# Rescheduling a fused pre-norm attention and top-1 expert block: start-up PSUM banks, layernorm and scaling slots, and tail PE work

A Trainium2 kernel in raw Bass, reviewed for correctness before it was run.

## The reference

~~~python
import numpy as np
import jax
import jax.numpy as jnp
def _softmax(x, axis=-1):
    return jax.nn.softmax(x, axis=axis)
def _gelu(x):
    return jax.nn.gelu(x, approximate=True)
def _silu(x):
    return jax.nn.silu(x)
def _sigmoid(x):
    return jax.nn.sigmoid(x)
def _layernorm(x, axis=-1, eps=1e-05):
    m = jnp.mean(x, axis=axis, keepdims=True)
    v = jnp.var(x, axis=axis, keepdims=True)
    return (x - m) / jnp.sqrt(v + eps)
def _scatter_add(tgt, idx, src, axis=0):
    return tgt.at[idx].add(src)
def _segment_sum(src, seg, n):
    return jax.ops.segment_sum(src, seg, n)
kernel_name = 'mk_seq_preln_d1_jaxref_r8_a2981b'
def setup_inputs(seed: int=0):
    np.random.seed(seed)
    _w = jnp.asarray
    def _L0_attn_setup():
        import jax, jax.numpy as jnp
        import numpy as np
        D_K, D_MODEL, NUM_HEADS = (64, 128, 16)
        def _xavier(key, shape):
            fan_in, fan_out = (shape[-2], shape[-1])
            limit = float(np.sqrt(6.0 / (fan_in + fan_out)))
            return jax.random.uniform(key, shape, jnp.float32, -limit, limit)
        key = jax.random.key(seed)
        kx, kq, kk, kv, ko = jax.random.split(key, 5)
        x = jax.random.normal(kx, (2, 256, D_MODEL), dtype=jnp.float32)
        w_q = _xavier(kq, (NUM_HEADS, D_MODEL, D_K))
        w_k = _xavier(kk, (NUM_HEADS, D_MODEL, D_K))
        w_v = _xavier(kv, (NUM_HEADS, D_MODEL, D_K))
        w_o = _xavier(ko, (NUM_HEADS * D_K, D_MODEL))
        return {'x': x, 'w_q': w_q, 'w_k': w_k, 'w_v': w_v, 'w_o': w_o}
    _L0_attn_in = _L0_attn_setup()
    def _L0_ffn_setup():
        import math
        import jax, jax.numpy as jnp
        import numpy as np
        B, S, D, F, E = (8, 256, 128, 512, 8)
        CAPACITY_FACTOR = 1.0
        key = jax.random.key(seed)
        k1, k2, k3, k4 = jax.random.split(key, 4)
        x = jax.random.normal(k1, (B, S, D), dtype=jnp.float32)
        Wr = jax.random.normal(k2, (D, E), dtype=jnp.float32) * (1.0 / math.sqrt(D))
        W1 = jax.random.normal(k3, (E, D, F), dtype=jnp.float32) * (1.0 / math.sqrt(D))
        W2 = jax.random.normal(k4, (E, F, D), dtype=jnp.float32) * (1.0 / math.sqrt(F))
        return {'x': x, 'Wr': Wr, 'W1': W1, 'W2': W2}
    _L0_ffn_in = _L0_ffn_setup()
    _d = {'L0_attn_x': _L0_attn_in['x'], 'L0_attn_w_q': _L0_attn_in['w_q'], 'L0_attn_w_k': _L0_attn_in['w_k'], 'L0_attn_w_v': _L0_attn_in['w_v'], 'L0_attn_w_o': _L0_attn_in['w_o'], 'L0_ffn_Wr': _L0_ffn_in['Wr'], 'L0_ffn_W1': _L0_ffn_in['W1'], 'L0_ffn_W2': _L0_ffn_in['W2']}
    _x0 = _d['L0_attn_x']
    _d['L0_attn_x'] = jax.random.normal(jax.random.fold_in(jax.random.key(seed), 1), (4, 1024, 128), dtype=_x0.dtype)
    del _x0
    return _d
def reference(L0_attn_x, L0_attn_w_q, L0_attn_w_k, L0_attn_w_v, L0_attn_w_o, L0_ffn_Wr, L0_ffn_W1, L0_ffn_W2):
    def _L0_attn_ref(x, w_q, w_k, w_v, w_o):
        import jax, jax.numpy as jnp
        import numpy as np
        D_K, D_MODEL, NUM_HEADS = (64, 128, 16)
        def _xavier(key, shape):
            fan_in, fan_out = (shape[-2], shape[-1])
            limit = float(np.sqrt(6.0 / (fan_in + fan_out)))
            return jax.random.uniform(key, shape, jnp.float32, -limit, limit)
        scale = 1.0 / jnp.sqrt(jnp.asarray(D_K, dtype=jnp.float32))
        q = jnp.einsum('bsd,hdk->bhsk', x, w_q)
        k = jnp.einsum('bsd,hdk->bhsk', x, w_k)
        v = jnp.einsum('bsd,hdk->bhsk', x, w_v)
        scores = jnp.einsum('bhqk,bhmk->bhqm', q, k) * scale
        weights = jax.nn.softmax(scores, axis=-1)
        z = jnp.einsum('bhqm,bhmk->bhqk', weights, v)
        b, h, s, dk = z.shape
        z = jnp.transpose(z, (0, 2, 1, 3)).reshape(b, s, h * dk)
        z = jnp.einsum('bse,ed->bsd', z, w_o)
        return x + z
    def _L0_ffn_ref(x, Wr, W1, W2):
        import math
        import jax, jax.numpy as jnp
        import numpy as np
        B, S, D, F, E = (8, 256, 128, 512, 8)
        CAPACITY_FACTOR = 1.0
        b, s, d = x.shape
        t = b * s
        cap = max(math.ceil(t * CAPACITY_FACTOR / E), 1)
        xf = x.reshape(t, d)
        probs = jax.nn.softmax(xf.astype(jnp.float32) @ Wr, axis=-1)
        eidx = jnp.argmax(probs, axis=-1)
        p_tok = jnp.take_along_axis(probs, eidx[:, None], axis=1)[:, 0]
        onehot = jax.nn.one_hot(eidx, E, dtype=jnp.int32)
        rank_all = jnp.cumsum(onehot, axis=0) - onehot
        rank = jnp.take_along_axis(rank_all, eidx[:, None], axis=1)[:, 0]
        keep = rank < cap
        slot = jnp.where(keep, rank, cap)
        dispatch = jnp.zeros((E, cap + 1), dtype=jnp.int32).at[eidx, slot].set(jnp.arange(t, dtype=jnp.int32))
        valid = jnp.zeros((E, cap + 1), dtype=bool).at[eidx, slot].set(keep)
        dispatch = dispatch[:, :cap]
        valid = valid[:, :cap]
        xe = xf[dispatch]
        h = jnp.maximum(jnp.einsum('ecd,edf->ecf', xe, W1), 0.0)
        ye = jnp.einsum('ecf,efd->ecd', h, W2)
        pe = p_tok[dispatch]
        ye = ye * (pe * valid.astype(ye.dtype))[:, :, None]
        y = jnp.zeros((t, d), dtype=x.dtype).at[dispatch.reshape(-1)].add(ye.reshape(E * cap, d).astype(x.dtype))
        return y.reshape(b, s, d)
    x = L0_attn_x
    x = x + _L0_attn_ref(_layernorm(x, axis=-1), L0_attn_w_q, L0_attn_w_k, L0_attn_w_v, L0_attn_w_o)
    x = x + _L0_ffn_ref(_layernorm(x, axis=-1), L0_ffn_Wr, L0_ffn_W1, L0_ffn_W2)
    return x
_drawn_inputs = setup_inputs
def setup_inputs(seed=0):
    import zlib
    import numpy as np
    out = dict(_drawn_inputs(seed))
    spreads = {}
    factors = {}
    for name, (base, spread) in spreads.items():
        noise = np.random.default_rng([zlib.crc32(name.encode()), seed]).standard_normal(out[name].shape)
        drawn = base * np.exp(spread * noise) if base else spread * noise
        out[name] = jnp.asarray(drawn.astype(out[name].dtype))
    for name, factor in factors.items():
        out[name] = (out[name] * factor).astype(out[name].dtype)
    return out
~~~

## The kernel before

This version passed the check below.

Parts that the change does not touch are left out, as marked.

~~~python
from contextlib import ExitStack
import concourse.bass as bass
from concourse import mybir
F32 = mybir.dt.float32
F32R = mybir.dt.float32r
I32 = mybir.dt.int32
U32 = mybir.dt.uint32
BF16 = mybir.dt.bfloat16
ALU = mybir.AluOpType
ACT = mybir.ActivationFunctionType
AX_X = mybir.AxisListType.X
P = 128
HALF = 512
EPS = 1e-5
OCTS = 4
def block_kernel(nc, x_in, w_q, w_k, w_v, w_o, w_r, w_1, w_2, out):
    B, S, D = x_in.shape
    H, _, DK = w_q.shape
    E, _, F = w_1.shape
    T = B * S
    TT = T // P
    QT = S // P
    KT = S // P
    HT = HALF // P
    PAIRS = B * H // 2
    HALVES = 2 * PAIRS
    HP = H // 2
    CAP = -(-T // E)
    FC = F // P
    ST = CAP // P
    SCALE = 1.0 / float(DK) ** 0.5
    KC = DK + 1
    UNITS = 2 * KT
# ... lines 34 to 40 left out
    W = 2 * D + 2
    slots_d = nc.dram_tensor("tokens_by_slot", (E * CAP, W), F32, kind="Internal").ap()
    out_rows = out.rearrange("b s d -> (b s) d")
    with ExitStack() as ctx:
        def sb(name, shape, dt=F32):
            return ctx.enter_context(nc.sbuf_tensor(name, shape, dt))
        def sem(name):
            return ctx.enter_context(nc.semaphore(name))
# ... lines 49 to 66 left out
        with ExitStack() as later:
            def sb_later(name, shape, dt=F32):
                return later.enter_context(nc.sbuf_tensor(name, shape, dt))
# ... lines 70 to 87 left out
        V = [sb(f"V{i}", [P, KT * P]) for i in range(2)]
# ... lines 89 to 95 left out
        XE = min(E, KT * S // (ST * W))
# ... lines 97 to 104 left out
        ps_w = ctx.enter_context(nc.psum_tensor("ps_w", [P, 2 * S], F32))
        ps_m = [ctx.enter_context(nc.psum_tensor(f"ps_m{i}", [P, S], F32)) for i in range(2)]
# ... lines 107 to 201 left out
        def turn_bank(b, g):
            return ps_s[g] if b == 0 else lent_turn
        def sums_bank(j, h):
            return lent_qk if (j, h) == (LAST, 0) else ps_s[2]
        end_heads = [[[lent_max, lent_turn]] * 2, [[lent_max, lent_turn], ps_s[0:2]]]
        end_sums = [lent_qk, ps_z]
        end_turns = [lent_qk, lent_max]
        def down_bank(e, st):
            if e == E - 1:
                return [lent_out, lent_max, ps_s[2], lent_turn][st][:, 0:P]
            return [ps_z, lent_out][e % 2][:, st * P:(st + 1) * P]
        def qk_bank(j, use):
            return {(1, 0): ps_s[1], (1, 2): lent_turn}.get((j, use), lent_qk)
        first_k = [ps_m[0][:, g * HALF:(g + 1) * HALF] for g in range(2)]
        first_q = [ps_m[1][:, 0:HALF], ps_s[0]]
        first_keys = ring[:, 0:S]
        first_rest_k, first_rest_q = (a[:, :].bitcast(F32R) for a in acc)
        block = ctx.enter_context(nc.Block())
        LAST_BY_PE = 2
        CLEAR_FROM, CLEARED = 3, 2 * P
        LAST = PAIRS - 1
        def joint(j):
            return j < LAST - 1
        def sums_no(j, h):
            return j + 1 if joint(j) else 2 * j + h + 1 - (LAST - 1)
        def outputs(j, oct):
            if known(j, LAST):
# ... lines 229 to 235 left out
        SPLIT_IN = {0: 0}
        SPLIT_IN.update((HP * b - 2, b) for b in range(1, B))
        def early(j, ahead):
            return j + ahead if 1 <= j + ahead < B else None
        ROUTE_FROM = PAIRS - 9
# ... lines 241 to 244 left out
        ROUTED = [(b, 0, QT) for b in range(B - 1)] + [(B - 1, g * HT, HT) for g in range(2)]
# ... lines 246 to 257 left out
        def _(sp):
            for g in range(2):
                sp.dma_start(x2[:, g * HALF:(g + 1) * HALF].rearrange("p (n d) -> p n d", d=D),
                             x_t[0][:, g * HT:(g + 1) * HT, :]).then_inc(x_loaded[0] if g else x_first, 16)
            def load_tokens(b):
                sp.dma_start(x2[:, b * S:(b + 1) * S].rearrange("p (n d) -> p n d", d=D),
# ... lines 264 to 283 left out
            def place_first():
                own = [slice(0, DK), slice(DK, P)]
                sp.wait_ge(first_cast, 4)
                for p in range(2):
                    sp.dma_start(keysB[0][p][0:DK, :].bitcast(F32),
                                 keysA[0][p][own[p], :].bitcast(F32)).then_inc(first_placed[0], 16)
                for g in range(2):
                    c = slice(g * HALF, (g + 1) * HALF)
                    sp.wait_ge(first_cast, 6 + 2 * g)
                    for p in range(2):
                        sp.dma_start(queriesA[0][p][own[1 - p], c].bitcast(F32),
                                     queriesA[0][p][own[p], c].bitcast(F32)).then_inc(first_placed[g], 16)
                    if g == 0:
                        sp.wait_ge(first_low, 2)
                        sp.dma_start(queriesB[0][1][0:DK, c].bitcast(F32),
                                     first_rest_q[own[1], c].bitcast(F32)).then_inc(first_placed[g], 16)
                        sp.wait_ge(first_key_low, 4)
                        for p in range(2):
# ... lines 302 to 304 left out
                    else:
                        sp.wait_ge(first_low, 4)
                        sp.dma_start(queriesB[0][1][0:DK, c].bitcast(F32),
                                     first_rest_q[own[1], c].bitcast(F32)).then_inc(first_placed[g], 16)
            def place(j, par, use):
                half, p = divmod(use, 2)
# ... lines 311 to 316 left out
                if use < 3:
                    sp.dma_start(keysA[par][p][hi, c].bitcast(F32), k).then_inc(high_placed[s], 16)
                sp.dma_start(queriesA[par][p][hi, c].bitcast(F32), q).then_inc(high_placed[s], 16)
                sp.dma_start(queriesA[par][p][lo, c].bitcast(F32), q).then_inc(high_placed[s], 16)
                sp.dma_start(keysB[par][p][0:DK, c].bitcast(F32), k).then_inc(high_placed[s], 16)
                sp.wait_ge(qk_low, 4 * (j - 1) + use + 1)
# ... lines 323 to 363 left out
            def store_residual(b):
                if b < B - 1:
                    sp.wait_ge(wo_added, 2 * HP * (b + 1))
                else:
                    sp.wait_ge(end_added, QT)
                sp.dma_start(out_t[b], x2[:, b * S:(b + 1) * S].rearrange("p (n d) -> p n d", d=D)
                             ).then_inc(residual_stored, 16)
# ... lines 371 to 381 left out
            for b in range(B):
                sp.wait_ge(scattered[b], 16 * QT)
            for e in range(E):
                if e >= XE:
# ... lines 386 to 391 left out
        def _(pool):
# ... lines 393 to 406 left out
            def then(ins):
                steps[0] += 1
                ins.then_inc(root_chain, 1)
                pool.wait_ge(root_chain, steps[0])
            def inverse_root(n):
                v, y, t = (roots[:, n, k, :] for k in range(3))
                pool.wait_ge(moments_ready, 2 * n + 2)
# ... lines 414 to 423 left out
                pool.tensor_scalar(t, t, -1.0, 0.0, ALU.mult, ALU.add).then_inc(root_ready, 1)
            def residual(b):
                pool.wait_ge(h_ready, 2 * b + 2)
                at = x2[:, b * S:(b + 1) * S].rearrange("p (t d) -> p t d", d=D)
# ... lines 428 to 436 left out
            def number_rows(b):
                if b == 0:
                    pool.wait_ge(slots_cleared, 16 * (E * CAP // CLEARED))
                if b >= 2:
                    pool.wait_ge(scattered[b - 2], 16 * QT)
                pool.iota(rows[b % 2][:, :, W - 1].bitcast(I32), pattern=[[P, QT]], base=b * S,
                          channel_multiplier=1).then_inc(row_numbers, 1)
            def scatter(u, tiles):
                b, t0, nt = ROUTED[u]
                pool.wait_ge(row_numbers, b + 1)
# ... lines 447 to 449 left out
                for t in tiles:
                    i = b * QT + t
                    pool.indirect_dma_start(
                        out=slots_d, in_=rows[b % 2][:, t, :], in_offset=None,
                        out_offset=bass.IndirectOffsetOnAxis(ap=scatter_at[:, i:i + 1].bitcast(U32), axis=0),
                        bounds_check=E * CAP - 1, oob_is_err=False).then_inc(scattered[b], 16)
            def split_low_weights(j, par):
                pool.wait_ge(w_high_split, j - 1)
# ... lines 458 to 464 left out
            def add_up(j, h, kt):
                pool.wait_ge(exp_done, 2 * UNITS * j + UNITS * h + 2 * kt + 2)
                if kt == 1:
                    if not (j == 0):
                        pool.wait_ge(sums_done, sums_no(j - 1, h))
                    before = P_both(0)
                else:
                    pool.wait_ge(summed, 7 * (2 * j + h) + kt - 1)
                    before = acc[h][:, :]
                pool.tensor_tensor(acc[h][:, :], before, P_both(kt), ALU.add).then_inc(summed, 1)
            def pair(j, par, b):
                for h in range(2):
                    for kt in range(1, KT - LAST_BY_PE if known(j, LAST) and h == 1 else KT):
                        if (h, kt) == (0, 4) and not known(j, LAST - 1, LAST):
                            split_low_weights(j + 2, par)
                        if j in SPLIT_IN and kt == (3 if known(j, 0) and h == 1 else 5):
                            split_low_tokens(SPLIT_IN[j], h)
                        if early(j, 1) is not None and (h, kt) == (1, 1):
                            inverse_root(early(j, 1))
                        if early(j, 0) is not None and (h, kt) == (0, 5):
                            residual(early(j, 0))
                        if routed(j, "a") is not None and (h, kt) == (1, 5):
                            inverse_root(B + routed(j, "a"))
                        if routed(j, "b") is not None and (h, kt) == (0, 3):
                            number_rows(routed(j, "b"))
                        if known(j, LAST) and (h, kt) == (0, 3):
                            number_rows(B - 1)
                        if routed(j, "d") is not None and h == 1 and kt % 2 == 1:
                            scatter(routed(j, "d"), [kt // 2])
                        if routed(j, "e") is not None and (h, kt) == (0, 1):
                            scatter(routed(j, "e"), range(4, QT))
                        add_up(j, h, kt)
            in_order(pool, pair)
# ... lines 498 to 500 left out
            for e in range(E):
                for n in range(ST):
                    pool.wait_ge(ye_ready, e * ST + n + 1)
                    pool.indirect_dma_start(
                        out=out_rows, in_=ye[e % 2][:, n * D:(n + 1) * D], in_offset=None,
                        out_offset=bass.IndirectOffsetOnAxis(ap=xe(e)[:, n, W - 1:W].bitcast(U32), axis=0),
                        bounds_check=T - 1, oob_is_err=False).then_inc(stored[e % 2], 16)
        @block.scalar
        def _(act):
            def copy_hT(b, g):
                n = 2 * b + g
                act.wait_ge(h_turned, n + 1)
# ... lines 513 to 533 left out
            def normalise(n, b, g, tile, done):
# ... lines 535 to 539 left out
                ins.then_inc(done, 1)
            def first_norm(b, g):
                if b >= 2:
                    act.wait_ge(residual_ready, b - 1)
# ... lines 544 to 565 left out
            def cast_first(done, bank, to, c):
                act.wait_ge(qk_done, done)
                for p, r in enumerate((slice(0, DK), slice(DK, P))):
                    act.activation(to[0][p][r, c], bank[r, :], ACT.Copy).then_inc(first_cast, 1)
            def cast_qk(j, par, use):
                s = use % 2
                bank = qk_bank(j, use)
                if not (known(j, 1) and use < 2):
                    act.wait_ge(high_placed[s], (112 if s else 128) * (j - 1) + 64 * (use // 2))
                    act.wait_ge(qk_low, 4 * (j - 1) + use - 1)
                act.wait_ge(qk_done, 4 * j + use + 1)
# ... lines 577 to 582 left out
            def split_high_tokens(b, g):
# ... lines 584 to 587 left out
                act.activation(h_high[:, c], hT[:, at:at + HALF], ACT.Copy).then_inc(high_split, 1)
            def copy_v(j, par, half, bank):
                act.wait_ge(v_done, 2 * j + half + 1)
                act.activation(V[par][:, half * HALF:(half + 1) * HALF], bank,
                               ACT.Copy).then_inc(v_copied, 1)
            def copy_max(j, h, bank):
                act.wait_ge(c_turned, 2 * j + h + 1)
                act.activation(mxt[h][:, :], bank[0:2 * HT, 0:P], ACT.Copy).then_inc(c_copied, 1)
            def copy_z(j, h):
                act.wait_ge(pv_done, 2 * (2 * j + h) + 2)
                if j >= 2:
                    act.wait_ge(wo_done, out_no(j - 2, h))
                act.activation(z[j % 2][h][:, :], ps_z[:, :], ACT.Copy).then_inc(z_copied, 1)
            def copy_sums_out(j, h):
                act.wait_ge(sums_done, sums_no(j, h))
# ... lines 603 to 610 left out
            def unit(j, oct, k):
# ... lines 612 to 616 left out
                act.wait_ge(scores_ready, 2 * UNITS * j + 8 * oct + k + 1)
                act.activation(P_tile(kt, p), ps_s[k % 3][:, :], ACT.Exp, scale=SCALE).then_inc(exp_done, 1)
            def pair(j, par, b):
                nxt = 1 - par
                last = known(j, LAST)
                for oct in range(OCTS):
# ... lines 623 to 639 left out
                    unit(j, oct, 4)
                    if oct in (0, 2) and not last:
                        copy_v(j + 1, nxt, oct // 2, lent_out)
                    if known(j, 0) and oct == 0:
                        cast_qk(1, 1, 2)
                    if oct == 1:
                        copy_max(j, 1, lent_max)
                    if oct == 3 and not last:
                        copy_max(j + 1, 0, lent_max)
                    if early(j, 0) is not None and oct in (1, 2):
                        copy_hT(early(j, 0), oct - 1)
                    if routed(j, "c") is not None and oct < 2:
                        copy_h2T(routed(j, "c"), oct)
                    for k in range(5, 8):
                        unit(j, oct, k)
                    if oct == 0 and not known(j, LAST - 1, LAST):
                        split_high_weights(j + 2, par)
                    if j in SPLIT_IN and oct in (0, 2):
                        split_high_tokens(SPLIT_IN[j], oct // 2)
                    if early(j, 1) is not None and oct == 3:
                        first_norm(early(j, 1), 0)
                    if early(j, 0) is not None and oct == 0:
                        first_norm(early(j, 0), 1)
                    if CLEAR_FROM <= j < CLEAR_FROM + E * CAP // CLEARED // OCTS:
                        clear_slots(OCTS * (j - CLEAR_FROM) + oct)
                    if routed(j, "b") is not None and oct >= 2:
                        second_norm(routed(j, "b"), oct - 2)
                    if routed(j, "c") is not None and oct < 2:
                        copy_sums(routed(j, "c"), oct)
                    if routed(j, "c") is not None and oct == 3:
                        shares(routed(j, "c"))
            first_half, second_half = slice(0, HALF), slice(HALF, S)
            cast_first(1, first_k[0], keysA, first_half)
            cast_first(2, first_k[1], keysA, second_half)
            cast_first(3, first_q[0], queriesA, first_half)
            for g in range(2):
                act.activation(first_keys[:, g * HALF:(g + 1) * HALF], first_k[g], ACT.Copy).then_inc(first_copied, 1)
            copy_max(0, 0, lent_max)
            cast_first(4, first_q[1], queriesA, second_half)
            cast_qk(1, 1, 0)
            copy_v(0, 0, 0, ps_s[2])
            copy_v(0, 0, 1, ps_z)
            in_order(act, pair)
            act.wait_ge(logits_done, B - 1)
            end_copy(0, 0)
            end_copy(0, 1)
            copy_z(LAST, 1)
            copy_sums(B - 1, 0)
            end_norm(0)
            shares(B - 1)
            copy_sums_out(LAST, 1)
# ... lines 691 to 719 left out
        def _(dve):
# ... lines 721 to 743 left out
            def first_moments(b, g):
                dve.wait_ge(x_first if (b, g) == (0, 0) else x_loaded[b], 16)
                find_moments(b, b, g)
            def inverse_root(n, c):
                v, y, t = (roots[:, n, k, c] for k in range(3))
                dve.wait_ge(moments_ready, 2 * n + -(-c.stop // HT))
                then(dve.tensor_scalar(v, moments[:, n, c, 1], EPS, None, ALU.add))
                then(dve.tensor_scalar(y.bitcast(I32), v.bitcast(I32), -0.5, float(0x5F3759DF), ALU.mult, ALU.add))
                for _ in range(3):
                    then(newton(v, y, t))
            def first_norm(g):
                for t in range(g * HT, (g + 1) * HT):
                    ins = dve.tensor_scalar(h_tok(0)[:, t, :], x2[:, t * D:(t + 1) * D], moments[:, 0, t, 0:1],
# ... lines 757 to 806 left out
            def find_shares(u):
# ... lines 808 to 812 left out
                dve.reciprocal(rows[b % 2][:, t0:t0 + nt, 2 * D], total).then_inc(index_ready, 1)
            def low_qk(j, use):
                s = use % 2
                if not (j == 1 and use < 2):
                    dve.wait_ge(low_placed[s], 32 * (2 * (j - 1) + use // 2))
                dve.wait_ge(qk_cast, 4 * (j - 1) + use + 1)
                dve.tensor_tensor(qk_rest[s][:, :], qk_bank(j, use), qk_high[s][:, :].bitcast(F32),
                                  ALU.subtract).then_inc(qk_low, 1)
            def low_first(cast, bank, high, rest, c):
                for p, r in enumerate((slice(0, DK), slice(DK, P))):
                    dve.wait_ge(first_cast, cast + p + 1)
                    dve.tensor_tensor(rest[p][r, c], bank[r, :], high[0][p][r, c].bitcast(F32),
                                      ALU.subtract).then_inc(first_low, 1)
            def reduce_max(v, h, qt, p, banks=0):
                dve.wait_ge(m_done[p], v + 1)
                dve.tensor_reduce(mxw[h][:, p * HT + qt:p * HT + qt + 1], ps_v[banks][p], AX_X, ALU.max).then_inc(maxed, 1)
            def recip(j, h, quarter):
                c = slice(quarter * P, (quarter + 1) * P)
                dve.wait_ge(sums_copied, sums_no(j, h))
                dve.reciprocal(sums[:, c], sums[:, c]).then_inc(recip_done, 1)
            def scale_z(j, h):
                if joint(j):
                    dve.wait_ge(spread[h], 64 * (j + 1))
# ... lines 836 to 845 left out
            def end_half(h):
# ... lines 847 to 855 left out
                for k in range(2):
                    tiles = range(h * HT + 2 * k, h * HT + 2 * k + 2)
                    dve.wait_ge(end_out, HT if h == 0 else tiles[-1] + 1)
                    for t in tiles:
                        c = slice((t - h * HT) * P, (t - h * HT + 1) * P)
# ... lines 861 to 896 left out
            def pair(j, par, b):
                nxt = 1 - par
                first, last = known(j, 0), known(j, LAST)
                for oct in range(OCTS):
                    v = 8 * j + 6 + 2 * oct
                    h, qt = (1, 2) if oct == 0 else (0, 2 * oct - 2) if oct < 3 else (1, 0)
                    if not (last and oct >= 2):
                        vh, vqt = ((1, 1), (1, 3), (0, 1), (0, 3))[oct]
                        reduce_max(v - 1, vh, vqt, 1)
                        reduce_max(v - 1, vh, vqt, 0)
                    if oct == 0 and j >= 2:
                        scale_z(j - 2, 1)
                    if oct == (0 if last else 3) and not first:
                        scale_z(j - 1, 0)
                    if oct == 2 and last:
                        scale_z(j - 1, 1)
                    if oct == 1 and not first:
                        recip(j - 1, 1, 0)
                    if oct == 3 and known(j, LAST - 1):
                        recip(j, 0, 0)
                    if last and oct == 3:
                        end_half(0)
                    if first and oct == 0:
                        low_qk(1, 1)
                    if oct < 2 and not last:
                        low_qk(j + 1, 2 + oct)
                    if oct >= 2 and not known(j, LAST - 1, LAST):
                        low_qk(j + 2, oct - 2)
                    if outputs(j, oct) is not None:
                        add_out(*outputs(j, oct), lent_out)
                    if oct == 1 and not first:
                        recip(j - 1, 1, 1)
                    if oct == 3 and known(j, LAST - 1):
                        recip(j, 0, 1)
                    if routed(j, "c") is not None and oct == 2:
                        choose(routed(j, "c"), lent_turn)
                    if routed(j, "d") is not None and oct == 0:
                        find_slots(routed(j, "d"), lent_turn)
                    if not (last and oct >= 1):
                        if oct in (1, 3) and not (first and oct == 1):
                            dve.wait_ge(c_turned, 2 * j + (1 if oct == 1 else 2))
                        reduce_max(v, h, qt, 1)
                        reduce_max(v, h, qt, 0)
                    if oct == 1 and not first:
                        recip(j - 1, 1, 2)
                        recip(j - 1, 1, 3)
                    if oct == 3 and known(j, LAST - 1):
                        recip(j, 0, 2)
                        recip(j, 0, 3)
                    if early(j, 1) is not None and oct in (0, 2):
                        first_moments(early(j, 1), oct // 2)
                    if routed(j, "a") is not None and oct in (0, 2):
                        second_moments(routed(j, "a"), oct // 2)
                    if routed(j, "c") is not None and oct == 2:
                        add_totals(routed(j, "c"))
                    if routed(j, "d") is not None and oct == 0:
                        find_shares(routed(j, "d"))
            first_half, second_half = slice(0, HALF), slice(HALF, S)
            low_first(4, first_q[0], queriesA, [queriesB[0][0], first_rest_q], first_half)
            for v in range(4):
                for p in (1, 0):
                    reduce_max(v, 0, v, p, 1 - v % 2)
            low_first(6, first_q[1], queriesA, [queriesB[0][0], first_rest_q], second_half)
            low_qk(1, 0)
            for p in (1, 0):
                reduce_max(4, 1, 0, p)
            in_order(dve, pair)
            end_root(0)
            end_root_done(0)
            choose(B - 1, lent_out)
            end_shift(B - 1)
            add_totals(B - 1)
            find_slots(B - 1, lent_out)
            find_shares(B - 1)
            end_half(1)
            end_root(1)
# ... lines 973 to 1016 left out
        def _(pe):
            pe.wait_ge(consts, 3)
            pe.wait_ge(dve_consts, 4)
            def spin(times):
                for _ in range(times):
                    pe.matmul(ps_z[:, 0:P], ident[:, :], ident[:, :], start=True, stop=True)
# ... lines 1023 to 1027 left out
            def project_qk(j, par, use, b):
# ... lines 1029 to 1040 left out
                mm.then_inc(qk_done, 1)
            def project_v(j, par, half, b, bank):
                pe.wait_ge(w_loaded[par], 48 * (j // 2) + 48)
                for i in range(HT):
# ... lines 1045 to 1048 left out
            def project_first(w, c, bank):
                pe.wait_ge(w_loaded[0], 48)
                pe.matmul(bank, wst[0][:, w], hT[:, c], start=True, stop=True).then_inc(qk_done, 1)
            def max_scores(v, par, h, qt, banks=0):
                at = h * HALF + qt * P
                if v >= 4:
# ... lines 1055 to 1057 left out
                for kh in range(2):
                    for p in (1, 0):
                        r = slice(p * DK, (p + 1) * DK)
                        mm = pe.matmul(ps_v[banks][p][:, kh * HALF:(kh + 1) * HALF], queriesA[par][p][r, at:at + P],
                                       keysA[par][p][r, kh * HALF:(kh + 1) * HALF], start=True, stop=True)
                        if kh == 1:
                            mm.then_inc(m_done[p], 1)
            def highs_placed(j):
                pe.wait_ge(high_placed[0], 128 * j)
                pe.wait_ge(high_placed[1], 112 * j - 48)
                pe.wait_ge(key_direct, j)
            def later_highs_placed(j):
                pe.wait_ge(high_placed[1], 112 * j)
            def operands_placed(j):
                if j == 0:
                    pe.wait_ge(first_placed[0], 16 * 7)
                    pe.wait_ge(first_low, 4)
                    pe.wait_ge(qk_low, 1)
                    pe.wait_ge(keys_filled, 4)
                else:
                    for s in range(2):
                        pe.wait_ge(low_placed[s], 64 * j)
            def turn_max(j, h, bank):
                pe.wait_ge(maxed, 8 * (2 * j + h) + 8)
                pe.transpose(bank[0:2 * HT, 0:P], mxw[h][:, :], ident[:, :]).then_inc(c_turned, 1)
            def scores(j, par, oct, k):
# ... lines 1084 to 1095 left out
                c = slice(h * HALF, (h + 1) * HALF)
                t = slice(kt * P, (kt + 1) * P)
                pe.matmul(ps_s[k % 3][:, :], keysA[par][p][:, t], queriesA[par][p][:, c], start=True, stop=False)
                pe.matmul(ps_s[k % 3][:, :], keysB[par][p][:, t], queriesB[par][p][:, c], start=False,
                          stop=True).then_inc(scores_ready, 1)
            def values(j, par, oct):
                h = oct // 2
                if oct == 0:
                    pe.wait_ge(v_copied, 2 * j + 2)
                if oct % 2 == 0 and not (known(j, 0) and oct == 0):
                    pe.wait_ge(z_copied, 2 * j + h)
                for i in range(4):
                    kt = 4 * (oct % 2) + i
                    pe.wait_ge(exp_done, 2 * UNITS * j + 8 * oct + 2 * i + 2)
                    for p in range(2):
                        mm = pe.matmul(ps_z[p * DK:(p + 1) * DK, :],
                                       V[par][:, kt * P + p * DK:kt * P + (p + 1) * DK], P_tile(kt, p),
                                       start=(kt == 0), stop=(kt == KT - 1))
                mm.then_inc(pv_done, 1)
            def sums_by_pe(j, h, by_pe):
                for kt in range(KT - by_pe, KT):
                    for p in range(2):
                        pe.matmul(sums_bank(j, h)[p * DK:(p + 1) * DK, :], ones[:, :], P_tile(kt, p),
                                  start=(kt == KT - by_pe), stop=False)
            def softmax_sums(j, h, by_pe=0):
                bank = sums_bank(j, h)
                pe.wait_ge(summed, 7 * (2 * j + h) + 7 - by_pe)
                if joint(j):
                    for p in range(2):
                        for half in range(2):
                            at = p * DK + half * DK // 2
                            mm = pe.matmul(bank[at:at + DK // 2, :], ones[:, 0:DK // 2],
                                           acc[half][:, p * HALF:(p + 1) * HALF], start=True, stop=True)
# ... lines 1129 to 1143 left out
            def turn_h2(b, g):
# ... lines 1145 to 1147 left out
                mm.then_inc(h2_turned, 1)
            def make_logits(u, bank, tiles):
                b, t0, nt = ROUTED[u]
                pe.wait_ge(wr_loaded, 16)
                if b < B - 1:
                    pe.wait_ge(h2T_ready, 2 * b + 2)
                else:
                    if u == B:
                        pe.wait_ge(ranks_read, B)
                    pe.wait_ge(end_copied, (t0 + tiles[-1]) // 2 + 1)
                for t in tiles:
                    mm = pe.matmul(bank[:, t * E:(t + 1) * E], h2T[:, (t0 + t) * P:(t0 + t + 1) * P], wr[:, :],
# ... lines 1160 to 1162 left out
            def end_turn_sums(h):
# ... lines 1164 to 1168 left out
                mm.then_inc(sums_turned, 1)
            def end_project(h, tiles):
                pe.wait_ge(wo_loaded[LAST % 3], 16 * (LAST // 3) + 16)
                pe.wait_ge(z_copied, 2 * LAST + h + 1)
# ... lines 1173 to 1186 left out
            def count_ranks(u, bank):
# ... lines 1188 to 1193 left out
                for t in range(nt - 1):
                    one = hot_of(u)[:, t * E:(t + 1) * E].rearrange("p (o e) -> p o e", o=1)
                    mm = pe.matmul(made[:, t + 1:nt, :], ones_b[:, :], one.to_broadcast([P, nt - 1 - t, E]),
                                   start=False, stop=(u == 0 and t == nt - 2), skip_group_check=True)
                for w in range(u):
                    mm = pe.matmul(made, ones_b[:, :], totals[:, w:w + 1, :].to_broadcast([P, nt, E]),
                                   start=False, stop=(w == u - 1), skip_group_check=True)
                mm.then_inc(ranks_done, 1)
            def pair(j, par, b):
                nxt = 1 - par
                first, last = known(j, 0), known(j, LAST)
                next_b, second_b = (j + 1) // HP, (j + 2) // HP
                for oct in range(OCTS):
                    all_out = 16 * j + 12 + 4 * oct
                    turn = (early(j, 0), oct - 1) if early(j, 0) is not None and oct in (1, 2) else None
                    c = routed(j, "c")
                    for k in range(3):
                        if k == 2 and oct == 1 and not first:
                            pe.wait_ge(sums_copied, sums_no(j - 1, 1))
                        if k == 2 and oct == 3 and known(j, LAST - 1):
                            pe.wait_ge(sums_copied, sums_no(j, 0))
                        scores(j, par, oct, k)
                    if not last and oct < 2:
                        pe.wait_ge(maxed, all_out - 1)
                        project_qk(j + 1, nxt, 1 if first and oct == 0 else 2 + oct, next_b)
                    if oct >= 2 and not known(j, LAST - 1, LAST):
                        pe.wait_ge(maxed, all_out - 1)
# ... lines 1221 to 1253 left out
                    if visits:
# ... lines 1255 to 1262 left out
                        if turn is not None:
                            pe.wait_ge(hT_ready, 2 * turn[0] + turn[1] + 1)
                        if c is not None and oct < 2:
                            pe.wait_ge(h2T_ready, 2 * c + oct + 1)
# ... lines 1267 to 1276 left out
                    def visit(v, second):
                        if oct == 0:
                            max_scores(v, par, 1, 2 + second)
                        elif oct < 3:
                            max_scores(v, nxt, 0, 2 * oct - 2 + second)
                        else:
                            max_scores(v, nxt, 1, second)
                    if visits:
                        visit(v, 0)
                    if last and oct == 3:
                        end_turn(0, 0)
                        end_turn(0, 1)
                    values(j, par, oct)
                    if oct == 0 and not first:
                        softmax_sums(j - 1, 1)
                    if oct == 2 and not joint(j):
                        softmax_sums(j, 0)
                    if visits:
                        visit(v + 1, 1)
            spin(16)
            for g in range(2):
                turn_h(0, g)
            first_half, second_half = slice(0, HALF), slice(HALF, S)
            pe.wait_ge(hT_ready, 1)
            project_first(slice(P, 2 * P), first_half, first_k[0])
            pe.wait_ge(hT_ready, 2)
            project_first(slice(P, 2 * P), second_half, first_k[1])
            project_first(slice(0, P), first_half, first_q[0])
            pe.wait_ge(first_cast, 6)
            max_scores(0, 0, 0, 0, 1)
            pe.wait_ge(first_low, 2)
            pe.wait_ge(first_copied, 2)
            max_scores(1, 0, 0, 1)
            for v in range(2, 4):
                max_scores(v, 0, 0, v, 1 - v % 2)
            pe.wait_ge(maxed, 6)
            project_first(slice(0, P), second_half, first_q[1])
            turn_max(0, 0, lent_max)
            project_qk(1, 1, 0, 0)
            pe.wait_ge(first_cast, 8)
            pe.wait_ge(c_copied, 1)
            max_scores(4, 0, 1, 0)
            project_v(0, 0, 0, 0, ps_s[2])
            project_v(0, 0, 1, 0, ps_z)
            max_scores(5, 0, 1, 1)
            pe.wait_ge(v_copied, 2)
            pe.wait_ge(first_low, 4)
            in_order(pe, pair)
            pe.wait_ge(wo_added, 2 * LAST)
            make_logits(B - 1, lent_out, range(HT))
            sums_by_pe(LAST, 1, LAST_BY_PE)
            count_ranks(B - 1, lent_out)
            softmax_sums(LAST, 1, LAST_BY_PE)
            pe.wait_ge(end_copied, 2)
            end_project(1, range(2))
            end_turn_sums(1)
            end_project(1, range(2, HT))
            for k in range(2):
                end_turn(1, k)
                make_logits(B, lent_out, range(2 * k, 2 * k + 2))
            count_ranks(B, lent_out)
            spin(40)
            ps_t = [lent_qk, lent_turn]
            def turn_tokens(e):
                pe.wait_ge(xe_loaded[e % XE], 16 * (e // XE + 1))
                if e >= 2:
                    pe.wait_ge(xeT_ready, e - 1)
                for i in range(ST):
                    mm = pe.transpose(ps_t[e % 2][:, i * P:(i + 1) * P], xe(e)[:, i, 0:D], ident[:, :])
                mm.then_inc(xe_turned, 1)
            def down(e):
# ... lines 1348 to 1381 left out
_INS = ["L0_attn_x", "L0_attn_w_q", "L0_attn_w_k", "L0_attn_w_v", "L0_attn_w_o", "L0_ffn_Wr", "L0_ffn_W1", "L0_ffn_W2"]
def kernel(**inputs):
# ... lines 1384 to 1389 left out
    for name in _INS:
        a = _np.ascontiguousarray(inputs[name])
        arrays[f"in_{name}"] = a
        args.append(nc.dram_tensor(f"in_{name}", a.shape, _mybir.dt.from_np(a.dtype), kind="ExternalInput").ap())
    shape = inputs["L0_attn_x"].shape
    args.append(nc.dram_tensor("out_0", shape, _mybir.dt.float32, kind="ExternalOutput").ap())
# ... lines 1396 to 1399 left out
~~~

## The change

The change shortens stalls without altering the arithmetic. At start-up the second query half moves to `ps_z` and its low part is computed inside the first pair, so the first scores wait for less. Layernorm roots, norms, transposes and residuals move to later slots, and `scale_z` moves behind the row maxima that PE waits for. At the end, row sums start earlier and short runs of identity matmuls keep PE busy through the last normalisation and the scatter.

~~~diff
--- before.py
+++ after.py
@@ -212,9 +212,9 @@
             return [ps_z, lent_out][e % 2][:, st * P:(st + 1) * P]
         def qk_bank(j, use):
             return {(1, 0): ps_s[1], (1, 2): lent_turn}.get((j, use), lent_qk)
         first_k = [ps_m[0][:, g * HALF:(g + 1) * HALF] for g in range(2)]
-        first_q = [ps_m[1][:, 0:HALF], ps_s[0]]
+        first_q = [ps_m[1][:, 0:HALF], ps_z]
         first_keys = ring[:, 0:S]
         first_rest_k, first_rest_q = (a[:, :].bitcast(F32R) for a in acc)
         block = ctx.enter_context(nc.Block())
         LAST_BY_PE = 2
@@ -478,14 +478,14 @@
                         if (h, kt) == (0, 4) and not known(j, LAST - 1, LAST):
                             split_low_weights(j + 2, par)
                         if j in SPLIT_IN and kt == (3 if known(j, 0) and h == 1 else 5):
                             split_low_tokens(SPLIT_IN[j], h)
-                        if early(j, 1) is not None and (h, kt) == (1, 1):
-                            inverse_root(early(j, 1))
-                        if early(j, 0) is not None and (h, kt) == (0, 5):
-                            residual(early(j, 0))
-                        if routed(j, "a") is not None and (h, kt) == (1, 5):
-                            inverse_root(B + routed(j, "a"))
+                        if early(j, 0) is not None and (h, kt) == (0, 1):
+                            inverse_root(early(j, 0))
+                        if early(j, -1) is not None and (h, kt) == (0, 1):
+                            residual(early(j, -1))
+                        if routed(j, "b") is not None and (h, kt) == (0, 1):
+                            inverse_root(B + routed(j, "b"))
                         if routed(j, "b") is not None and (h, kt) == (0, 3):
                             number_rows(routed(j, "b"))
                         if known(j, LAST) and (h, kt) == (0, 3):
                             number_rows(B - 1)
@@ -645,22 +645,20 @@
                     if oct == 1:
                         copy_max(j, 1, lent_max)
                     if oct == 3 and not last:
                         copy_max(j + 1, 0, lent_max)
-                    if early(j, 0) is not None and oct in (1, 2):
-                        copy_hT(early(j, 0), oct - 1)
+                    if early(j, 0) is not None and oct >= 2:
+                        copy_hT(early(j, 0), oct - 2)
                     if routed(j, "c") is not None and oct < 2:
                         copy_h2T(routed(j, "c"), oct)
                     for k in range(5, 8):
                         unit(j, oct, k)
                     if oct == 0 and not known(j, LAST - 1, LAST):
                         split_high_weights(j + 2, par)
                     if j in SPLIT_IN and oct in (0, 2):
                         split_high_tokens(SPLIT_IN[j], oct // 2)
-                    if early(j, 1) is not None and oct == 3:
-                        first_norm(early(j, 1), 0)
-                    if early(j, 0) is not None and oct == 0:
-                        first_norm(early(j, 0), 1)
+                    if early(j, 0) is not None and oct < 2:
+                        first_norm(early(j, 0), oct)
                     if CLEAR_FROM <= j < CLEAR_FROM + E * CAP // CLEARED // OCTS:
                         clear_slots(OCTS * (j - CLEAR_FROM) + oct)
                     if routed(j, "b") is not None and oct >= 2:
                         second_norm(routed(j, "b"), oct - 2)
@@ -673,13 +671,13 @@
             cast_first(2, first_k[1], keysA, second_half)
             cast_first(3, first_q[0], queriesA, first_half)
             for g in range(2):
                 act.activation(first_keys[:, g * HALF:(g + 1) * HALF], first_k[g], ACT.Copy).then_inc(first_copied, 1)
-            copy_max(0, 0, lent_max)
             cast_first(4, first_q[1], queriesA, second_half)
+            copy_max(0, 0, ps_s[0])
+            copy_v(0, 0, 0, ps_s[2])
             cast_qk(1, 1, 0)
-            copy_v(0, 0, 0, ps_s[2])
-            copy_v(0, 0, 1, ps_z)
+            copy_v(0, 0, 1, ps_s[0])
             in_order(act, pair)
             act.wait_ge(logits_done, B - 1)
             end_copy(0, 0)
             end_copy(0, 1)
@@ -903,12 +901,8 @@
                     if not (last and oct >= 2):
                         vh, vqt = ((1, 1), (1, 3), (0, 1), (0, 3))[oct]
                         reduce_max(v - 1, vh, vqt, 1)
                         reduce_max(v - 1, vh, vqt, 0)
-                    if oct == 0 and j >= 2:
-                        scale_z(j - 2, 1)
-                    if oct == (0 if last else 3) and not first:
-                        scale_z(j - 1, 0)
                     if oct == 2 and last:
                         scale_z(j - 1, 1)
                     if oct == 1 and not first:
                         recip(j - 1, 1, 0)
@@ -917,8 +911,9 @@
                     if last and oct == 3:
                         end_half(0)
                     if first and oct == 0:
                         low_qk(1, 1)
+                        low_first(6, first_q[1], queriesA, [queriesB[0][0], first_rest_q], slice(HALF, S))
                     if oct < 2 and not last:
                         low_qk(j + 1, 2 + oct)
                     if oct >= 2 and not known(j, LAST - 1, LAST):
                         low_qk(j + 2, oct - 2)
@@ -936,8 +931,12 @@
                         if oct in (1, 3) and not (first and oct == 1):
                             dve.wait_ge(c_turned, 2 * j + (1 if oct == 1 else 2))
                         reduce_max(v, h, qt, 1)
                         reduce_max(v, h, qt, 0)
+                    if oct == 0 and j >= 2:
+                        scale_z(j - 2, 1)
+                    if oct == (0 if last else 3) and not first:
+                        scale_z(j - 1, 0)
                     if oct == 1 and not first:
                         recip(j - 1, 1, 2)
                         recip(j - 1, 1, 3)
                     if oct == 3 and known(j, LAST - 1):
@@ -955,12 +954,11 @@
             low_first(4, first_q[0], queriesA, [queriesB[0][0], first_rest_q], first_half)
             for v in range(4):
                 for p in (1, 0):
                     reduce_max(v, 0, v, p, 1 - v % 2)
-            low_first(6, first_q[1], queriesA, [queriesB[0][0], first_rest_q], second_half)
-            low_qk(1, 0)
             for p in (1, 0):
                 reduce_max(4, 1, 0, p)
+            low_qk(1, 0)
             in_order(dve, pair)
             end_root(0)
             end_root_done(0)
             choose(B - 1, lent_out)
@@ -1070,9 +1068,9 @@
                 pe.wait_ge(high_placed[1], 112 * j)
             def operands_placed(j):
                 if j == 0:
                     pe.wait_ge(first_placed[0], 16 * 7)
-                    pe.wait_ge(first_low, 4)
+                    pe.wait_ge(first_low, 2)
                     pe.wait_ge(qk_low, 1)
                     pe.wait_ge(keys_filled, 4)
                 else:
                     for s in range(2):
@@ -1101,8 +1099,10 @@
             def values(j, par, oct):
                 h = oct // 2
                 if oct == 0:
                     pe.wait_ge(v_copied, 2 * j + 2)
+                if oct == 0 and j == 0:
+                    pe.wait_ge(first_low, 4)
                 if oct % 2 == 0 and not (known(j, 0) and oct == 0):
                     pe.wait_ge(z_copied, 2 * j + h)
                 for i in range(4):
                     kt = 4 * (oct % 2) + i
@@ -1111,13 +1111,13 @@
                         mm = pe.matmul(ps_z[p * DK:(p + 1) * DK, :],
                                        V[par][:, kt * P + p * DK:kt * P + (p + 1) * DK], P_tile(kt, p),
                                        start=(kt == 0), stop=(kt == KT - 1))
                 mm.then_inc(pv_done, 1)
-            def sums_by_pe(j, h, by_pe):
-                for kt in range(KT - by_pe, KT):
+            def sums_by_pe(j, h, tiles):
+                for kt in tiles:
                     for p in range(2):
                         pe.matmul(sums_bank(j, h)[p * DK:(p + 1) * DK, :], ones[:, :], P_tile(kt, p),
-                                  start=(kt == KT - by_pe), stop=False)
+                                  start=(kt == KT - LAST_BY_PE), stop=False)
             def softmax_sums(j, h, by_pe=0):
                 bank = sums_bank(j, h)
                 pe.wait_ge(summed, 7 * (2 * j + h) + 7 - by_pe)
                 if joint(j):
@@ -1204,9 +1204,9 @@
                 first, last = known(j, 0), known(j, LAST)
                 next_b, second_b = (j + 1) // HP, (j + 2) // HP
                 for oct in range(OCTS):
                     all_out = 16 * j + 12 + 4 * oct
-                    turn = (early(j, 0), oct - 1) if early(j, 0) is not None and oct in (1, 2) else None
+                    turn = (early(j, 0), oct - 2) if early(j, 0) is not None and oct >= 2 else None
                     c = routed(j, "c")
                     for k in range(3):
                         if k == 2 and oct == 1 and not first:
                             pe.wait_ge(sums_copied, sums_no(j - 1, 1))
@@ -1282,12 +1282,12 @@
                         else:
                             max_scores(v, nxt, 1, second)
                     if visits:
                         visit(v, 0)
+                    values(j, par, oct)
                     if last and oct == 3:
                         end_turn(0, 0)
                         end_turn(0, 1)
-                    values(j, par, oct)
                     if oct == 0 and not first:
                         softmax_sums(j - 1, 1)
                     if oct == 2 and not joint(j):
                         softmax_sums(j, 0)
@@ -1310,33 +1310,38 @@
             for v in range(2, 4):
                 max_scores(v, 0, 0, v, 1 - v % 2)
             pe.wait_ge(maxed, 6)
             project_first(slice(0, P), second_half, first_q[1])
-            turn_max(0, 0, lent_max)
+            project_v(0, 0, 0, 0, ps_s[2])
+            turn_max(0, 0, ps_s[0])
+            pe.wait_ge(first_cast, 8)
+            max_scores(4, 0, 1, 0)
             project_qk(1, 1, 0, 0)
-            pe.wait_ge(first_cast, 8)
             pe.wait_ge(c_copied, 1)
-            max_scores(4, 0, 1, 0)
-            project_v(0, 0, 0, 0, ps_s[2])
-            project_v(0, 0, 1, 0, ps_z)
+            project_v(0, 0, 1, 0, ps_s[0])
             max_scores(5, 0, 1, 1)
             pe.wait_ge(v_copied, 2)
-            pe.wait_ge(first_low, 4)
             in_order(pe, pair)
+            sums_by_pe(LAST, 1, range(KT - LAST_BY_PE, KT - 1))
             pe.wait_ge(wo_added, 2 * LAST)
             make_logits(B - 1, lent_out, range(HT))
-            sums_by_pe(LAST, 1, LAST_BY_PE)
+            sums_by_pe(LAST, 1, range(KT - 1, KT))
             count_ranks(B - 1, lent_out)
             softmax_sums(LAST, 1, LAST_BY_PE)
             pe.wait_ge(end_copied, 2)
             end_project(1, range(2))
             end_turn_sums(1)
             end_project(1, range(2, HT))
+            spin(12)
             for k in range(2):
                 end_turn(1, k)
                 make_logits(B, lent_out, range(2 * k, 2 * k + 2))
             count_ranks(B, lent_out)
-            spin(40)
+            spin(32)
+            for n in range(HT, QT):
+                pe.wait_ge(scattered[B - 1], 16 * n + 16)
+                spin(8)
+            spin(14)
             ps_t = [lent_qk, lent_turn]
             def turn_tokens(e):
                 pe.wait_ge(xe_loaded[e % XE], 16 * (e // XE + 1))
                 if e >= 2:
~~~

## The check

The check is the build for the chip, then a run in the instruction-level simulator with its race detector on. The run must end, and the outputs must be finite and agree with the reference within bounds. The ways it can end:

A. it passes
B. a data race: two accesses to the same memory (SBUF, PSUM or DRAM) that nothing orders, a PSUM bank conflict among them
C. a semaphore race: a wait that different increments can meet, or an increment or clear that is not ordered with a wait and can change what the wait sees
D. deadlock or hang: instructions wait on each other for ever, whether the build finds the cycle, the simulator stops, or the run times out
E. NaN or inf turns up in an output or on the way
F. wrong values: finite, but they differ from the reference by more than the check allows
G. a read of memory that was never written or still holds another tile's data, or an access out of bounds
H. the build refuses the kernel: no space, an operand or instruction that the hardware rules do not allow, or a check of the builder such as low-precision accumulation
I. the chip stops the program with an error

## The review, before the run

Hidden lines are inferred from their callers.

**Start-up banks.** `first_q[1]` is now `ps_z`.
- PE writes it after `maxed >= 6`, so maxima 0 to 2 have been read, including both uses of the alternate banks.
- ACT reads it in `cast_first(4, ...)`. DVE reads it in `low_first(6, ...)`, now in pair 0, octet 0.
- PE's next write to `ps_z` is `values(0, ..., 0)`, which now waits `first_low, 4`. Closed.
- `ps_s[0]` takes `turn_max`, then `project_v` after `c_copied >= 1`, then scores after `v_copied >= 2`. Closed.
- `ps_s[1]` is protected by `qk_low >= 1`, and `ps_s[2]` by `v_copied`.

**Start-up cycles.**
- `first_low` reaches 4 after `low_qk(1, 1)`. That needs PE's `project_qk(1, ..., 1)`, issued after three scores and before `values`.
- SP blocks in `place_first` until then. ACT's `cast_qk(1, 1, 2)` needs `high_placed[0] >= 64` from SP, but comes after the `cast_qk` that feeds `low_qk(1, 1)`. No cycle.
- `queriesB` second half is first read in octet 2, after that wait.
- `first_rest_q` shares `acc[1]`. Pool first writes it after `exp_done >= 20`, behind the octet 2 scores.

**Layernorm moves.**
- Batch b's root is at pair b, its norms at octets 0 and 1, its turns and copies at octets 2 and 3, and its residual at the start of pair b+1.
- `first_norm(2, 0)` needs `residual_ready >= 1`, which Pool gives before pair 2.
- The tokens are first consumed near pair 6. The order of `root_ready` increments is unchanged.
- The second-layernorm root moves to stage "b", still ahead of `second_norm`.

**`scale_z` later.** This would hang if PE projected that same output before the octet's max scores. Before the last pair `lent_out` holds V in octets 0 and 2, so outputs fall in octets 1 and 3. Two-pair buffering of `z` suggests the (j-2, h) outputs go there. Probably safe, though `outputs` is hidden.

**Split row sums.** kt = 6 starts the group and kt = 7 continues it in `ps_s[2]`. `values(LAST, ..., 3)` has already waited for every exp, so the bank is free. Safe.

**Tail spins: least trusted place.** `spin` writes `ps_z[:, 0:P]`. In the tail `ps_z` is a live buffer: `end_sums = [lent_qk, ps_z]`, so `end_turn_sums(1)` puts the transposed row sums of the last half there and raises `sums_turned`. DVE must read them in `end_half(1)` to scale the last head outputs.

The new PE order is `end_turn_sums(1)`, `end_project(1, range(2, HT))`, `spin(12)`.
- The visible waits of `end_project` are `wo_loaded` and `z_copied`, already met by the first `end_project(1, ...)`.
- Its second pair of tiles uses `ps_s[0:2]`, banks of its own, so it has no reason to wait for DVE.
- Nothing therefore orders DVE's read of `ps_z` before the spin's write. `sums_turned` orders only the transpose before the read.
- DVE still has `find_slots(B - 1)` and `find_shares(B - 1)` before `end_half(1)`, so PE probably gets there first.

The old `spin(40)` was safe because `end_turn(1, k)` stood before it and needs rows that `end_half(1)` produces. `spin(12)` sits ahead of that wait. It overlaps the same columns in the same bank, which the Trainium skill's PSUM page also calls a collision when two engines touch one bank and quadrant together. With the detector off, an identity matrix would replace the first tile's sums, giving reciprocals of 0 or 1.

**Scatter waits.** `scattered[B - 1]` is now waited on at 80, 96 and 112 with several scatters possibly in flight. The skill's DMA page says partial increments of different transfers can meet such a count. Only spins hang on the first three waits, and PE reaches them after the `ps_z` conflict.

Chances: A 7%, B 72%, C 6%, D 6%, E 3%, F 4%, G 1%, H 1%, I 0%.

Forecast: B

## The result

The version failed with a data race.

~~~text
PsumBankConflict: PSUM bank conflict (core 0): DVE READ(ps_w) and the earlier PE WRITE(ps_w) both use PSUM bank 3, partitions 0-31, and nothing orders them: the earlier instruction is PE instruction #5333 and engine DVE is only synchronized with PE instructions through #5322. Two engines may not access one 2048-byte PSUM bank within the same 32-partition quadrant at the same time, reads included and whether or not their bytes overlap (here partitions 0-127 on PE and 0-127 on DVE): the bank is one single-ported RAM per partition and the hardware does not arbitrate. On trn2 the NEFF runs to completion and NRT reports TRAINIUM_NC_ERROR_TYPE_PSUM_COLLISION (NRT_EXEC_COMPLETED_WITH_ERR, code 1004), a colliding read can return corrupted data and a colliding Activation or DVE write is mostly dropped; measured for every pairing of a PE write, an Activation read or write and a DVE read or write in one block, clean across quadrants and across banks. Order the two with a semaphore wait, or put them on different banks. (neuron-cc's scheduler fences such pairs, in a pass concourse does not run; Tile serializes the accesses to each PSUM bank.)
Prior Instruction I-18883 :  PE Matmult out=[dt.float32@ps_w_set+1536:[[2048, 128], [1, 128]]] in=[dt.float32@ident_set:[[128, 128], [1, 128]], dt.float32@ident_set:[[128, 128], [1, 128]]] start_tensor_calc=True stop_tensor_calc=True tile_size=(128, 128) tile_position=(0, 0) 
Current Instruction I-10261 : DVE Reciprocal wait:S[row_numbers]>=4 out=[dt.float32@end_scale_set+8:[[16, 128], [1, 8]]] in=[dt.float32@ps_w_set+1536:[[2048, 128], [64, 8]]]  update:S[end_inverse]++1
~~~

## The repair

A later version passed the same check. Against the failing version:

~~~diff
--- before.py
+++ after.py
@@ -1009,21 +1009,21 @@
                 if e + 1 < E:
                     low_tokens(e + 1)
                 if e == E - 2:
                     finish(E - 3)
             finish(E - 1)
         @block.tensor
         def _(pe):
             pe.wait_ge(consts, 3)
             pe.wait_ge(dve_consts, 4)
-            def spin(times):
+            def spin(times, bank=ps_z):
                 for _ in range(times):
-                    pe.matmul(ps_z[:, 0:P], ident[:, :], ident[:, :], start=True, stop=True)
+                    pe.matmul(bank[:, 0:P], ident[:, :], ident[:, :], start=True, stop=True)
             def turn_h(b, g):
                 pe.wait_ge(h_ready, 2 * b + g + 1)
                 for i in range(HT):
                     mm = pe.transpose(turn_bank(b, g)[:, i * P:(i + 1) * P], h_tok(b)[:, HT * g + i, :], ident[:, :])
                 mm.then_inc(h_turned, 1)
             def project_qk(j, par, use, b):
                 half, p = divmod(use, 2)
                 w, c = slice(p * P, (p + 1) * P), slice(half * HALF, (half + 1) * HALF)
                 bank = qk_bank(j, use)
@@ -1325,28 +1325,26 @@
             pe.wait_ge(wo_added, 2 * LAST)
             make_logits(B - 1, lent_out, range(HT))
             sums_by_pe(LAST, 1, range(KT - 1, KT))
             count_ranks(B - 1, lent_out)
             softmax_sums(LAST, 1, LAST_BY_PE)
             pe.wait_ge(end_copied, 2)
             end_project(1, range(2))
             end_turn_sums(1)
             end_project(1, range(2, HT))
-            spin(12)
+            spin(12, ps_s[2])
             for k in range(2):
                 end_turn(1, k)
                 make_logits(B, lent_out, range(2 * k, 2 * k + 2))
             count_ranks(B, lent_out)
-            spin(32)
-            for n in range(HT, QT):
-                pe.wait_ge(scattered[B - 1], 16 * n + 16)
-                spin(8)
-            spin(14)
+            spin(64)
+            pe.wait_ge(scattered[B - 1], 16 * QT)
+            spin(20)
             ps_t = [lent_qk, lent_turn]
             def turn_tokens(e):
                 pe.wait_ge(xe_loaded[e % XE], 16 * (e // XE + 1))
                 if e >= 2:
                     pe.wait_ge(xeT_ready, e - 1)
                 for i in range(ST):
                     mm = pe.transpose(ps_t[e % 2][:, i * P:(i + 1) * P], xe(e)[:, i, 0:D], ident[:, :])
                 mm.then_inc(xe_turned, 1)
             def down(e):
~~~

## Which parts matter

Each of these was run through the same check:

- only the part of the repair at lines 1018 to 1020 (from `def spin(times):`) of the failing version: failed with a data race, as before
- only the part of the repair at lines 1339 to 1343 (from `spin(32)`) of the failing version: failed with a data race, as before
- the repair without its part at lines 1334 to 1334 (from `spin(12)`) of the failing version: failed with a data race, as before
- the repair without its part at lines 1339 to 1343 (from `spin(32)`) of the failing version: failed with a semaphore race ("SemaphoreRace: PE (I-18949) waits for semaphore $189 scattered3 >= 80, which can be met by Pool (I-3583) (incremented it to 16), Pool (I-3586) (incremented it to 32), Pool (I-3589) (incremented it to 48), Pool (I-3592) (incremented it to 64), Pool (I-3599) (incremented it to 80) and also by Pool (I-3592) (incremented it to 64), Pool (I-3599) (incremented it to 80), Pool (I-3602) (incremented it to 96), Pool (I-3605) (incremented it to 112), Pool (I-3608) (incremented it to 128): on hardware the wait may pass after either.")

## Why

The fault is `spin(12)`, placed between `end_project(1, range(2, HT))` and `end_turn(1, k)`. `spin` writes an identity product into `ps_z[:, 0:P]`. At that point `ps_z` still holds the transposed row sums of the last half, because `end_sums = [lent_qk, ps_z]`.

The tool message fits this.
- The PE instruction is a matmul with `ident_set` for both inputs, so it is a spin. It writes 128 columns from `ps_w_set+1536`, which is bank 3.
- The DVE instruction is a `Reciprocal` that reads eight elements with step 64 from the same address, at offsets 0, 64 and so on up to 448. It writes `end_scale_set+8` and raises `end_inverse`.
- Offsets 0 and 64 lie inside the 128 columns the spin overwrites. The conflict would exist without that overlap, since it goes by bank and quadrant.

In PE order stand `end_turn_sums(1)`, then `end_project(1, range(2, HT))`, then `spin(12)`, then `end_turn(1, k)`. `end_turn_sums` raises `sums_turned` (`mm.then_inc(sums_turned, 1)`). That can order the transposes before the DVE read, but it orders no later PE write. The tool gives DVE as synchronised with PE through #5322, while the write is #5333. The spin itself waits for nothing.

The earlier version had `spin(40)` on the same bank and passed. There it came after `end_turn(1, k)` and `count_ranks(B, lent_out)`. That this is what ordered DVE's read before the spin is an inference, because the waits in `end_turn` are not printed. It is supported by the repair, which keeps `spin(64)` on `ps_z` at that later place and passes.

The repair cures this with `spin(12, ps_s[2])`, using the new `bank` parameter of `spin`. Those twelve spins no longer touch `ps_z`. `ps_s[2]` held the last row sums (`sums_bank(LAST, 1)`), which ACT copies out. The pass shows the bank is free by then; the waits that make it so are hidden. The runs decide: the repair without line 1334 still fails with a data race. The new signature alone changes nothing, since its default is `ps_z`; that run also failed as before.

A second, independent fault stood behind the first. The loop `pe.wait_ge(scattered[B - 1], 16 * n + 16)` waits for 80, 96, 112 and 128. Eight scatters of 16 each raise that semaphore. For 80, different sets of five of the eight can supply the count, and the tool prints two such sets. The repair without lines 1339 to 1343 failed with exactly this semaphore race.

The single wait for `16 * QT`, which is 128, needs all eight increments, so only one set can meet it. That too is a cure. The part alone still fails with the data race. The new spin counts 64 and 20 come in the same part and were not run separately; nothing suggests that they matter to the check.

All the other moves in the change (start-up banks, layernorm slots, `scale_z`, the split row sums) remain in the passing version, so they are not the cause.

The evidence does not settle which of the twelve spins is #5333, nor which hidden line issues the `Reciprocal`; `end_half(1)` is likely. It also does not show what values the failing version would have produced.

## On a chip

The bank conflict can do harm: the Trainium skill's PSUM page says a TensorE write racing a VectorE read in one bank and quadrant raises a hardware error and can corrupt the read, and by the code a spin that lands first replaces sums with identity entries, mostly zeros, before a reciprocal. The hidden semaphore race can also occur on a chip by the DMA page, but by the printed code the waits for 80, 96 and 112 gate only spins, so an early pass would shift timing rather than results.

## The review in hindsight

The forecast and the cause were both right. The deciding step was asking what `ps_z` still held when a throwaway matmul wrote it, and finding `end_sums = [lent_qk, ps_z]` beside `spin`'s `ps_z[:, 0:P]`. The review then noticed that `sums_turned` "orders only the transpose before the read". It also explained why the old `spin(40)` was safe by its place after `end_turn(1, k)`, where a reviewer might have taken the earlier pass as cover for the new spin.

The review also saw the second fault, that the waits on `scattered[B - 1]` at 80, 96 and 112 can be met by partial increments of different scatters. It placed that after the `ps_z` conflict, which matches the runs.

One flaw is small. It said the overwritten sums would give "reciprocals of 0 or 1", which can be read as the results being 0 or 1. The reciprocal's input would be 0 or 1, so a spin that landed first would put a zero under a reciprocal on most partitions.

## What to carry to other kernels

A dummy matmul that keeps PE busy is a real PSUM write: when one is moved earlier, list what its bank holds at the new place and find the wait that puts the last read before it. A semaphore from producer to reader does not protect the reader from the producer engine's next write to that bank. When several DMAs in flight share one semaphore, a count below their total does not say which of them have landed, since different increments can supply it. After the first race is repaired, check the rest of the change again, because a run that stops at one fault can hide another.
